# A change to a kernel

A Trainium2 kernel in raw Bass. Each change is traced through the code before it is run; then its result is given, and at the end why.

## The inputs

From the reference program:

~~~python
kernel_name = 'mk_perceiver_d2_seqx_r8_da69f1'
~~~

The reference program's inputs, by name, type and shape:

~~~text
x: float32 [2, 128, 128]
ctx_1024: float32 [2, 2048, 128]
mask_Bx1xSxS2_ff0: float32 [2, 1, 128, 2048]
L0_xattn_wq: float32 [128, 16, 8]
L0_xattn_wk: float32 [128, 16, 8]
L0_xattn_wv: float32 [128, 16, 8]
L0_xattn_wo: float32 [16, 8, 128]
L0_attn_W_dq: float32 [64, 128]
L0_attn_W_uq: float32 [128, 64]
L0_attn_W_dkv: float32 [64, 128]
L0_attn_W_uk: float32 [128, 64]
L0_attn_W_uv: float32 [128, 64]
L0_attn_W_o: float32 [128, 128]
L0_ffn_W: float32 [8, 128, 128]
L0_ffn_b: float32 [8, 128]
L0_ffn_logits: float32 [8]
L0_ffn_u: float32 [8]
L1_xattn_Wq: float32 [128, 128]
L1_xattn_Wk: float32 [128, 128]
L1_xattn_Wv: float32 [128, 128]
L1_xattn_Wo: float32 [128, 128]
L1_xattn_bo: float32 [128]
L1_attn_attn_w: float32 [384, 128]
L1_attn_attn_b: float32 [384]
L1_attn_out_w: float32 [128, 128]
L1_attn_out_b: float32 [128]
L1_ffn_router_weight: float32 [16, 128]
L1_ffn_e_bias: float32 [16]
L1_ffn_gate_w: float32 [16, 64, 128]
L1_ffn_up_w: float32 [16, 64, 128]
L1_ffn_down_w: float32 [16, 128, 64]
L1_ffn_sh_gate_w: float32 [128, 128]
L1_ffn_sh_up_w: float32 [128, 128]
L1_ffn_sh_down_w: float32 [128, 128]
~~~

## The kernel

This version passes the check below. Parts that the changes do not touch are left out, as marked.

~~~python
from contextlib import ExitStack
import numpy as np
import concourse.bass as bass
from concourse import mybir
F32 = mybir.dt.float32
BF16 = mybir.dt.bfloat16
U16 = mybir.dt.uint16
U32 = mybir.dt.uint32
I32 = mybir.dt.int32
ALU = mybir.AluOpType
ACT = mybir.ActivationFunctionType
AX = mybir.AxisListType
P = 128
B = 2
H = 16
HD = P // H
SK = 2048
NP = H // 2
NN = NP * B
KB = SK // P
PARTS = 3
# ... lines 22 to 26 left out
VP = 32
U = 4
E = 16
FB = E * 64 // P
FB1 = FB + 1
GROUPS = 4
SCALE = float(HD) ** -0.5
BIG = 3.0e38
BIGHALF = 2.0e38
EPS = 1e-5
ROUTED_SCALE = 2.5
# ... lines 38 to 53 stand in the diff
def perceiver_kernel(nc, packA, packB, packC, packR, packM, ffnW, ffnb, mask, ctxT, selq_d, rep_d, out):
    with ExitStack() as ctx:
        def sb(name, shape, dt=F32):
            return ctx.enter_context(nc.sbuf_tensor(name, shape, dt))
        sems = {}
        def S(name):
            if name not in sems:
                sems[name] = ctx.enter_context(nc.semaphore(name))
            return sems[name]
        bank = ctx.enter_context(nc.psum_tensor("bank", [P, 8, 512], F32))
        kscr = nc.dram_tensor("k_scratch", (2, B, PARTS, H, HD, SK), BF16, kind="Internal").ap()
        wA = sb("wA", [P, PK_A_W])
        wB = sb("wB", [P, PK_B_W])
        wC = sb("wC", [64, PK_C_W])
# ... lines 68 to 71 left out
        selq = sb("selq", [P, PARTS * NP * P], BF16)
        rep = sb("rep", [E, FB * P])
        ident_b = sb("ident_b", [P, P], BF16)
        two_ident = sb("two_ident", [P, 2, P])
# ... lines 76 to 78 left out
        kpair = [sb(f"kpair{i}", [P, SK], BF16) for i in range(U)]
        vpair = [sb(f"vpair{i}", [P, KB, VP]) for i in range(2)]
        q_f = sb("q_f", [P, B * P])
# ... lines 82 to 98 left out
        y0 = sb("y0", [P, B])
        yt = sb("yt", [P, B])
# ... lines 101 to 110 stand in the diff
        o_flat = sb("o_flat", [P, B, 512])
        s_mx = sb("s_mx", [P, 8, 4])
        s_rec = sb("s_rec", [P, B, H])
        att = sb("att", [P, B, P])
        attT = sb("attT", [P, B * P])
        w_g = sb("w_g", [P, P])
        w_gT = sb("w_gT", [P, P])
        k_effT = sb("k_effT", [64, P])
        v_eff = sb("v_eff", [64, P])
        wk_eff = sb("wk_eff", [P, P])
        wv_eff = sb("wv_eff", [P, P])
        gum = sb("gum", [1, 64])
# ... lines 123 to 125 left out
        flag_f = sb("flag_f", [P, 2])
        flag_i = sb("flag_i", [1, 1], I32)
        ones_col = sb("ones_col", [P, 1])
# ... lines 129 to 149 left out
        def B_(k, w=P):
            return wB[:, PK_B[k]:PK_B[k] + w]
        def C_(k):
            return wC[:, PK_C[k]:PK_C[k] + P]
        def R_(k, w=P):
            return wR[0:1, PK_R[k]:PK_R[k] + w]
        ident = A_("ident")
        ones_row = R_("ones")
        sel_o = B_("sel_o", 18).rearrange("p (a c) -> p a c", a=2)
        WK = [A_("wk0"), B_("wk1")]
        WV = [A_("wv0"), B_("wv1")]
        WQ = [A_("wq0"), B_("wq1")]
        WO = [A_("wo0"), B_("wo1")]
# ... lines 163 to 171 stand in the diff
            sp.dma_start(wA[:, :], packA).then_inc(S("in_A"), 16)
# ... lines 173 to 185 stand in the diff
                                     kparts[:, kp, b * SK:(b + 1) * SK]).then_inc(S(f"k_stored{b}"), 16)
            def load_k(l, p, b, u):
                for a in range(2):
                    row = a * HOFF
                    for kp in range(PARTS):
                        times = K_TIMES[kp]
                        src = kscr[l, b, kp, bass.ds(p * 2 + a, 1), :, :].rearrange("h d t -> (h d) t")
                        src = src.unsqueeze(0).to_broadcast([times, HD, SK])
                        sp.dma_start(kpair[u][row:row + times * HD, :], src).then_inc(S(f"k_loaded{u}"), 16)
                        row += times * HD
            def cross_k(l):
                for b in range(B):
                    sp.wait_ge(S(f"k_stored{b}"), 16 * PARTS * (l + 1))
                for n in range(3):
# ... lines 200 to 205 stand in the diff
                        load_k(l, i * 2 + (u + 3) // 2, (u + 3) % B, (u + 3) % U)
                sp.wait_ge(S("b_done"), 8 * (NN * l + 12))
                load_k(l, NP - 1, 1, 3)
            store_k(0)
            sp.wait_ge(S("k_ones"), U)
            cross_k(0)
            sp.dma_start(wM[:, :], packM).then_inc(S("in_M"), 16)
            sp.dma_start(rep[:, :], rep_d).then_inc(S("in_M"), 16)
            store_k(1)
            sp.wait_ge(S("idx"), 1)
            idx = sp.value_load(gidx[0:1, 0:1], min_val=0, max_val=7)
            sp.dma_start(wsel[:, :], ffnW[bass.ds(idx, 1), :, :]).then_inc(S("in_sel"), 16)
            sp.dma_start(bsel[:, :], ffnb[bass.ds(idx, 1), :]).then_inc(S("in_sel"), 16)
            cross_k(1)
            sp.wait_ge(S("y_ready"), 2)
            sp.dma_start(out.rearrange("b t d -> t b d"), x).then_inc(S("out_done"), 16)
            sp.wait_ge(S("out_done"), 16)
        @block.gpsimd
        def _(pool):
# ... lines 225 to 237 stand in the diff
            def prep_k(l, c):
                pool.wait_ge(S("k_mid"), 8 * l + c + 1)
                cols = slice(c * 512, (c + 1) * 512)
                pool.tensor_tensor(kparts[:, 2, cols], k_rest[c % 2][:, :], kparts[:, 1, cols], ALU.subtract) \
                    .then_inc(S("k_low"), 1)
            def cross_v(l):
                pool.wait_ge(S("v_copied"), 8 * (l + 1))
# ... lines 245 to 250 left out
                with pool.Fori(0, 4) as i:
                    for u in range(U):
                        W = KB * VW
                        src = vl[:, bass.ds(i * (U * W) + u * W, W)].rearrange("p (k w) -> p k w", w=VW)
                        one(i * U + u, src, u)
            def causal(l):
                for w in range(8):
                    pool.wait_ge(S("s_copied"), 8 * l + w + 1)
                    v = s_sb[:, w, :].rearrange("p (h k) -> p h k", h=4)
# ... lines 260 to 271 stand in the diff
            pool.wait_ge(S("v_pair"), NN)
# ... lines 273 to 285 stand in the diff
            norm("n5")
            for f in range(FB):
                pool.wait_ge(S("f_inner"), f + 1)
                pool.wait_ge(S("f_weight"), f // 2 + 1)
                pool.tensor_tensor(f_h[:, f, :], f_h[:, f, :], f_c[:, f, :], ALU.mult).then_inc(S("f_scaled"), 1)
        @block.scalar
        def _(act):
# ... lines 293 to 298 left out
            def copy(dst, src, scale=1.0):
                return act.activation(dst, src, ACT.Copy, scale=scale)
            def prep_k(l, c):
                k = 8 * l + c
                act.wait_ge(S("k_proj"), k + 1)
                if l and c % 4 == 0:
                    act.wait_ge(S(f"k_stored{c // 4}"), 16 * PARTS)
                copy(kparts[:, 0, c * 512:(c + 1) * 512], bank[:, k_bank(l, c), :]).then_inc(S("k_high"), 1)
            def prep_v(l, c):
                act.wait_ge(S("v_proj"), 8 * l + c + 1)
                b, kb = c // 4, (c % 4) * 4
                copy(v_all[l][:, :, b, kb:kb + 4, 0:16].rearrange("p a k w -> p k a w"),
                     bank[:, v_bank(l, c), :].rearrange("p (k a w) -> p k a w", k=4, a=NP)).then_inc(S("v_copied"), 1)
            def norm(ph):
                act.wait_ge(S(f"{ph}_xnTp"), 1)
                copy(xnT[:, :], bank[:, 0, 0:256]).then_inc(S(f"{ph}_xnT"), 1)
            def query(l):
                act.wait_ge(S("q_proj"), l + 1)
                copy(q_f[:, :], bank[:, 1, 0:256], SCALE).then_inc(S("q_f"), 1)
                act.wait_ge(S("q_f"), l + 1)
                copy(q_parts[:, 0, :], q_f[:, :]).then_inc(S("q_high"), 1)
            def cross(l):
# ... lines 321 to 330 left out
                def take_o(n, u):
                    act.wait_ge(S("pv_done"), n * 4 + (C_PV + 4 * g0))
                    copy(o_sb[(u + 1) % 2][:, :], bank[:, 7, 0:256]).then_inc(S("o_taken"), 1)
# ... lines 334 to 360 left out
                with act.Fori(0, 3) as i:
                    for v in range(1, U + 1):
                        body(i * U + v, v, True, True)
                for v in range(1, U):
                    n = 12 + v
                    body(n, v, n + 3 < NN, n + 1 < NN, n - 14 if n >= 14 else None)
# ... lines 367 to 375 stand in the diff
                copy(v32[:, :, :, 0:HD], bank[:, 3, 0:256].rearrange("p (b h d) -> p b h d", b=B, d=HD)) \
# ... lines 377 to 385 stand in the diff
                    copy(pT[:, w, :], bank[:, w % 2, :]).then_inc(S("p_copied1"), 1)
# ... lines 387 to 394 stand in the diff
                        p_copy(w - 5)
# ... lines 396 to 402 stand in the diff
            act.wait_ge(S("in_R"), 16)
            link(act.activation(gum[:, 0:8], R_("u", 8), ACT.Ln))
            act.activation(gum[:, 8:16], gum[:, 0:8], ACT.Ln, scale=-1.0).then_inc(S("gum_ln"), 1)
            act.wait_ge(S("gum_shift"), 1)
# ... lines 407 to 432 stand in the diff
            norm("n5")
            act.wait_ge(S("r_logits"), 1)
# ... lines 435 to 443 left out
            copy(combT[:, :], bank[0:E, 2, 0:256]).then_inc(S("combT"), 1)
# ... lines 445 to 451 left out
        def _(dve):
# ... lines 453 to 463 left out
            V.memset(ones_col[:, :], 1.0).then_inc(S("exp_done"), C_EXP)
            V.memset(r_gs[:, :, :], -BIG).then_inc(S("o_div"), C_DIV)
# ... lines 466 to 472 stand in the diff
                for b in range(B):
# ... lines 474 to 481 stand in the diff
                link(V.tensor_scalar(yt[:, :], yt[:, :], -0.5, 1.5, ALU.mult, ALU.add))
                link(V.tensor_tensor(rstd[:, :], yt[:, :], y0[:, :], ALU.mult))
# ... lines 484 to 489 stand in the diff
                dve.wait_ge(S("k_high"), k + 1)
                if k >= 2:
                    dve.wait_ge(S("k_low"), k - 1)
                V.tensor_tensor(k_rest[c % 2][:, :], bank[:, k_bank(l, c), :], kparts[:, 0, cols], ALU.subtract) \
                    .then_inc(S("k_rest1"), 1)
                dve.wait_ge(S("k_rest1"), k + 1)
                V.tensor_copy(kparts[:, 1, cols], k_rest[c % 2][:, :]).then_inc(S("k_mid"), 1)
            def query(l):
                dve.wait_ge(S("q_high"), l + 1)
                link(V.tensor_tensor(q_rest[:, :], q_f[:, :], q_parts[:, 0, :], ALU.subtract))
                link(V.tensor_copy(q_parts[:, 1, :], q_rest[:, :]))
                V.tensor_tensor(q_parts[:, 2, :], q_rest[:, :], q_parts[:, 1, :], ALU.subtract) \
                    .then_inc(S("q_split"), 1)
            def cross(l):
# ... lines 504 to 509 left out
                def rows(n, u):
# ... lines 511 to 519 left out
                def divide(n, off, b):
                    ps = bank[:, 6, 256:256 + 18].rearrange("p (a c) -> p a c", a=2)
                    dve.wait_ge(S("o_heads"), n + 16 * l)
                    V.reciprocal(o_rec[:, :], ps[:, :, HD]).then_inc(S("o_rec"), 1)
# ... lines 524 to 537 left out
                for n in range(3):
                    for w in range(4):
                        maxima(n, n, w)
                    if n < 2:
                        rows(n, n)
                with dve.Fori(0, 3) as i:
                    for v in range(1, U + 1):
                        body(i * U + v, v, i, True, True)
                for v in range(1, U):
                    n = 12 + v
# ... lines 548 to 555 stand in the diff
                link(last)
# ... lines 557 to 571 stand in the diff
                        .then_inc(S("s_max"), 1)
                def s_sub(w):
                    dve.wait_ge(S("s_max"), 8 * l + w + 1)
                    v = s_sb[:, w, :].rearrange("p (h k) -> p h k", h=4)
                    V.tensor_tensor(v, v, s_mx[:, w, :].unsqueeze(2).to_broadcast([P, 4, P]), ALU.subtract) \
                        .then_inc(S("s_sub"), 1)
                def p_copy(w):
                    dve.wait_ge(S("p_trans"), 8 * l + w + 1)
                    V.tensor_copy(pT[:, w, :], bank[:, w % 2, :]).then_inc(S("p_copied0"), 1)
# ... lines 581 to 589 stand in the diff
                    dve.wait_ge(S("o_back"), 2 * l + b + 1)
                    o = bank[:, 5 + b, :].rearrange("p (h w) -> p h w", w=VP)
                    link(V.reciprocal(s_rec[:, b, :], o[:, :, HD]))
                    V.tensor_tensor(att[:, b, :].rearrange("p (h d) -> p h d", h=H), o[:, :, 0:HD],
                                    s_rec[:, b, :].unsqueeze(2).to_broadcast([P, H, HD]), ALU.mult) \
                        .then_inc(S("att"), 1)
                dve.wait_ge(S("att"), 2 * l + 2)
                if l == 0:
                    link(V.tensor_tensor(x[:, :, :], att[:, :, :], x[:, :, :], ALU.add))
                else:
                    dve.wait_ge(S("att_out"), 1)
                    link(V.tensor_tensor(x[:, :, :], bank[:, 4, 0:256].rearrange("p (b d) -> p b d", b=B), x[:, :, :],
                                         ALU.add))
            dve.wait_ge(S("in_R"), 16)
# ... lines 604 to 646 stand in the diff
            self_attention(1)
            norm("n5")
            dve.wait_ge(S("r_exp"), 1)
            link(V.tensor_scalar(r_e[:, :, :], r_e[:, :, :], 1.0, None, ALU.add))
            link(V.reciprocal(r_sc[:, :, :], r_e[:, :, :]))
            link(V.tensor_tensor(r_scb[:, :, :], r_sc[:, :, :],
                                 bank[:, 1, 64:64 + E].unsqueeze(1).to_broadcast([P, B, E]), ALU.add))
            g4 = r_scb[:, :, :].rearrange("p b (g k) -> p (b g) k", k=4)
            V.tensor_tensor(r_six[:, :, 0:3], g4[:, :, 0:3], g4[:, :, 1:4], ALU.add)
            V.tensor_tensor(r_six[:, :, 3:5], g4[:, :, 0:2], g4[:, :, 2:4], ALU.add)
# ... lines 657 to 683 left out
            V.tensor_tensor(comb[:, :, :], r_mr2[:, :, :], r_sum[:, :].unsqueeze(2).to_broadcast([P, B, E]),
                            ALU.mult).then_inc(S("comb"), 1)
            for f in range(FB1 + 1):
                if f < FB1:
# ... lines 688 to 690 left out
                    V.scalar_tensor_tensor(f_a[:, f % 2, :], f_t[:, f, :], 1.0, bank[:, 3 + f % 4, 0:256],
                                           ALU.add, ALU.mult).then_inc(S("f_silu"), 1)
# ... lines 693 to 697 left out
            for b in range(B):
                dve.wait_ge(S("down_done"), 1)
                V.tensor_tensor(x[:, b, :], bank[:, b, 0:P], x[:, b, :], ALU.add).then_inc(S("y_ready"), 1)
        @block.tensor
        def _(pe):
            T = nc.tensor
            def mm(out_, lhsT, rhs, start=True, stop=True, **kw):
                return T.matmul(out_, lhsT=lhsT, rhs=rhs, start=start, stop=stop, **kw)
            def prep_k(l, c):
# ... lines 707 to 719 stand in the diff
                last.then_inc(S("v_proj"), 1)
            def norm(ph):
                for b in range(B):
                    pe.wait_ge(S(f"{ph}_xn"), b + 1)
                    last = T.transpose(bank[:, 0, b * P:(b + 1) * P], xn[:, b, :], ident)
                last.then_inc(S(f"{ph}_xnTp"), 1)
                pe.wait_ge(S(f"{ph}_xnT"), 1)
            def query(l):
                mm(bank[:, 1, 0:256], WQ[l], xnT[:, :]).then_inc(S("q_proj"), 1)
            def cross(l, masked):
                g0 = NN * l
                def put(p_off, b, done, extra=None):
# ... lines 732 to 737 left out
                    last.then_inc(S(done), 1)
# ... lines 739 to 743 left out
                def a_unit(n, u, w):
                    if w == 0:
                        pe.wait_ge(S("qm_put"), n + (g0 + 1))
                        pe.wait_ge(S(f"k_loaded{u % U}"), (n - u % U) * 24 + 96 * (g0 // U + 1))
# ... lines 748 to 825 left out
                for k in range(4):
# ... lines 827 to 835 left out
                    if k < 3:
                        m, w = ahead[2 * k + 1]
                        a_unit(m, m, w)
                pe.wait_ge(S("qm_put"), g0 + 4)
                put_exp(1, p_of(0, 1), 1)
                with pe.Fori(0, 3) as i:
                    for v in range(1, U + 1):
                        body(i * U + v, v, i, True, True, True)
                for v in range(1, U):
                    n = 12 + v
# ... lines 846 to 848 left out
            def cross_out(l):
                pe.wait_ge(S("o_div"), 16 * (l + 1) + C_DIV)
                pe.wait_ge(S("max_done"), 4 * NN * (l + 1))
                if l == 0:
                    pe.wait_ge(S("k_rest1"), 8 + 3)
                for b in range(B):
# ... lines 855 to 888 stand in the diff
                        pe.wait_ge(S(f"p_copied{w % 2}"), 4 * l + w // 2)
                    for h in range(4):
                        last = T.transpose(bank[:, w % 2, h * P:(h + 1) * P], s_sb[:, w, h * P:(h + 1) * P], ident)
                    last.then_inc(S("p_trans"), 1)
                def values(w):
# ... lines 894 to 900 stand in the diff
                    pe.wait_ge(S("o_flat"), 2 * l + b + 1)
                    for g in range(4):
# ... lines 903 to 914 stand in the diff
                        transposes(w - 4)
                        if w >= 5:
# ... lines 917 to 920 left out
                if l:
                    pe.wait_ge(S("att"), 4)
                    for b in range(B):
                        last = T.transpose(bank[:, 3, b * P:(b + 1) * P], att[:, b, :], ident)
                    last.then_inc(S("attT_p"), 1)
                    pe.wait_ge(S("attT"), 1)
                    for b in range(B):
                        mm(bank[:, 4, b * P:(b + 1) * P], attT[:, b * P:(b + 1) * P], B_("aoT"), stop=False)
                        last = mm(bank[:, 4, b * P:(b + 1) * P], ones_row, R_("bout"), start=False)
                    last.then_inc(S("att_out"), 1)
            pe.wait_ge(S("in_A"), 16)
# ... lines 932 to 953 stand in the diff
            pe.wait_ge(S("q_split"), 1)
            pe.wait_ge(S("in_selq"), 16)
            pe.wait_ge(S("m_zero"), 2)
            pe.wait_ge(S("v_copied"), 8)
            pe.wait_ge(S("idents"), 1)
            entries = pe.value_load(flag_i[0:1, 0:1], min_val=0, max_val=P * B * SK)
            with pe.If(entries > 0):
                cross(0, True)
# ... lines 962 to 984 stand in the diff
            cross_out(1)
            norm("n4")
            self_attention(1)
            norm("n5")
            for b in range(B):
                mm(bank[:, 1, b * E:(b + 1) * E], xnT[:, b * P:(b + 1) * P], B_("router", E))
            mm(bank[:, 1, 64:64 + E], ones_row, R_("ebias", E)).then_inc(S("r_logits"), 1)
# ... lines 992 to 1032 left out
def constants():
    one = np.uint16(0x3F80)
    selq = np.zeros((P, PARTS, NP, P), np.uint16)
    for h in range(H):
        for s, (_, qp) in enumerate(SLOTS):
            for d in range(HD):
                selq[h * HD + d, qp, h // 2, (h % 2) * HOFF + s * HD + d] = one
    sel_o = np.zeros((P, 2, 9), np.float32)
    for t in range(4):
        for a in range(2):
            for d in range(HD):
# ... lines 1044 to 1060 stand in the diff
                            f["L0_xattn_wv"].reshape(P, P), f["L0_xattn_wo"].reshape(P, P), ident], axis=1)
    aw = f["L1_attn_attn_w"].reshape(H, 3, HD, P)
    ab = f["L1_attn_attn_b"].reshape(H, 3, HD)
    aq, ak, av = (aw[:, i].reshape(P, P).T for i in range(3))
# ... lines 1065 to 1071 stand in the diff
                            f["L1_ffn_e_bias"], np.ones(P, np.float32)])[None, :]
    down = np.concatenate([f["L1_ffn_down_w"].transpose(0, 2, 1).reshape(E * 64, P), f["L1_ffn_sh_down_w"].T], axis=0)
    packM = np.concatenate([f["L1_ffn_gate_w"].reshape(E * 64, P).T, f["L1_ffn_sh_gate_w"].T,
                            f["L1_ffn_up_w"].reshape(E * 64, P).T, f["L1_ffn_sh_up_w"].T,
                            down.reshape(FB1, P, P).transpose(1, 0, 2).reshape(P, FB1 * P)], axis=1)
    ctxT = f["ctx_1024"].reshape(B * SK, P).T
    ins = dict(packA=packA, packB=packB, packC=packC, packR=packR, packM=packM, ffnW=f["L0_ffn_W"], ffnb=f["L0_ffn_b"],
               mask=f["mask_Bx1xSxS2_ff0"], ctxT=ctxT, selq_d=selq, rep_d=rep)
# ... lines 1080 to 1089 left out
~~~

## The check

Each version is built for the chip and then run in the instruction-level simulator with its race detector on. The run must end, and the outputs must be finite and agree with the reference within bounds. A version can fail by a data race, a semaphore race, a deadlock, NaN or inf, wrong values, a read of memory that it has not written, or a refusal by the build. The simulator fills memory that was never written with NaN and refuses most reads of bytes that still belong to an earlier tile.

## Change 1, to the kernel above

~~~diff
--- before.py
+++ after.py
@@ -38,16 +38,16 @@
 PK_A = dict(x=0, wq0=256, wk0=384, wv0=512, wo0=640, ident=768)
 PK_A_W = 896
 PK_B = dict(wk1=0, wv1=128, wq1=256, wo1=384, w_oT=512, w_uv=640, w_uk=704, aq=768, ak=896, av=1024,
-            aoT=1152, router=1280, hsel=1296, sel_o=1300, bq=1318, bk=1319)
-PK_B_W = 1320
+            aoT=1152, router=1280, hsel=1296, qsel=1300, sel_o=1304, bq=1322, bk=1323)
+PK_B_W = 1324
 PK_C = dict(w_dq=0, w_uqT=128, w_dkv=256)
 PK_C_W = 384
 PK_R = dict(u=0, logits=8, bo1=16, bv=144, bout=272, ebias=400, ones=416)
 PK_R_W = 544
 PK_M = dict(gate=0, up=1152, down=2304)
 PK_M_W = 3456
-K1_BANK = (0, 1, 2, 3, 4, 5, 4, 3)
-K1_UNIT = 2
+K1_BANK = (0, 1, 2, 3, 2, 3, 2, 3)
+SUB_POOL = (1, 3, 5)
 C_EXP = 4
 C_PV = 16
 C_DIV = 2
@@ -101,10 +101,9 @@
         rstd = sb("rstd", [P, B])
         xn = sb("xn", [P, B, P])
         xnT = sb("xnT", [P, B * P])
-        qT = sb("qT", [P, B * P])
-        kT = sb("kT", [P, B * P])
         dead_v = v_all[0][:, :, :, :, :].rearrange("p a b k w -> p (a b k w)")
         kexp = dead_v[:, 0:B * 4 * P].rearrange("p (b j k) -> p b j k", b=B, j=4)
+        qexp = dead_v[:, B * 4 * P + B * H * VP:2 * B * 4 * P + B * H * VP].rearrange("p (b g q) -> p b g q", b=B, g=4)
         v32 = dead_v[:, B * 4 * P:B * 4 * P + B * H * VP].rearrange("p (b h w) -> p b h w", b=B, h=H)
         s_sb = sb("s_sb", [P, 2 * 4, 512])
         pT = mask_s[:, :, :].rearrange("p b (w n) -> p (b w) n", n=512)
@@ -163,9 +162,9 @@
         def r_bank(k):
             return 2 if k % 2 else 7
         def k_bank(l, c):
-            return K1_BANK[c] if l else 6 + c % 2
+            return K1_BANK[c] if l else 4 + c % 4
         def v_bank(l, c):
-            return 7 if l else 4 + c % 2
+            return 7 - c % 2 if l else 2 + c % 2
         block = ctx.enter_context(nc.Block())
         @block.sync
         def _(sp):
@@ -173,13 +172,12 @@
             for c in range(4):
                 sp.dma_start(ctxT_s[:, c * 1024:(c + 1) * 1024], ctxT[:, c * 1024:(c + 1) * 1024]) \
                     .then_inc(S(f"in_ctx{c}"), 16)
-            sp.dma_start(selq[:, :].bitcast(U16), selq_d).then_inc(S("in_selq"), 16)
-            sp.dma_start(wB[:, :], packB).then_inc(S("in_B"), 16)
-            sp.dma_start(wC[:, :], packC).then_inc(S("in_C"), 16)
             for b in range(B):
                 sp.dma_start(mask_s[:, b, :], mask[b, 0, :, :]).then_inc(S("in_mask"), 16)
             def store_k(l):
                 for b in range(B):
+                    if l == 0 and b:
+                        sp.dma_start(selq[:, :].bitcast(U16), selq_d).then_inc(S("in_selq"), 16)
                     sp.wait_ge(S("k_low"), 8 * l + 4 * b + 4)
                     for kp in range(PARTS):
                         sp.dma_start(kscr[l, b, kp, :, :, :],
@@ -200,6 +198,9 @@
                     if l:
                         sp.wait_ge(S("b_done"), 8 * (NN * l + n - 3))
                     load_k(l, n // B, n % B, n)
+                    if l == 0 and n == 1:
+                        sp.dma_start(wB[:, :], packB).then_inc(S("in_B"), 16)
+                        sp.dma_start(wC[:, :], packC).then_inc(S("in_C"), 16)
                 with sp.Fori(0, 3) as i:
                     for u in range(U):
                         sp.wait_ge(S("b_done"), i * 32 + (8 * (NN * l + u) + 1))
@@ -225,13 +226,8 @@
             pool.memset(mhalf[:, :], -0.5).then_inc(S("mhalf"), 1)
             for i in range(2):
                 pool.memset(vpair[i][:, :, :], 0.0).then_inc(S("v_zero"), 1)
-            for i in range(U):
+            for i in range(U // 2):
                 pool.memset(kpair[i][:, :], 1.0).then_inc(S("k_ones"), 1)
-            pool.wait_ge(S("in_A"), 16)
-            pool.tensor_copy(ident_b[:, :], ident)
-            for a in range(2):
-                last = pool.tensor_copy(two_ident[:, a, :], ident)
-            last.then_inc(S("idents"), 1)
             def norm(ph):
                 pool.wait_ge(S(f"{ph}_var"), 1)
                 pool.tensor_tensor(y0[:, :], ve[:, :], mhalf[:, :], ALU.pow).then_inc(S(f"{ph}_y0"), 1)
@@ -260,12 +256,20 @@
                     pool.affine_select(out=v, in_=v, compare_op=ALU.is_ge, fill=(-BIG if l == 0 else -10000.0),
                                        base=0, pattern=[[0, 4], [-1, P]], channel_multiplier=1) \
                         .then_inc(S("s_masked"), 1)
-                    if l == 0 and w == K1_UNIT:
-                        prep_k(1, 7)
+                    if w - 1 in SUB_POOL:
+                        pool.wait_ge(S("s_max"), 8 * l + w)
+                        v = s_sb[:, w - 1, :].rearrange("p (h k) -> p h k", h=4)
+                        pool.tensor_tensor(v, v, s_mx[:, w - 1, :].unsqueeze(2).to_broadcast([P, 4, P]),
+                                           ALU.subtract).then_inc(S("s_sub_pool"), 1)
             pool.wait_ge(S("mhalf"), 1)
             norm("n0")
             for c in range(8):
                 prep_k(0, c)
+            pool.wait_ge(S("in_A"), 16)
+            pool.tensor_copy(ident_b[:, :], ident)
+            for a in range(2):
+                last = pool.tensor_copy(two_ident[:, a, :], ident)
+            last.then_inc(S("idents"), 1)
             cross_v(0)
             for c in range(4):
                 prep_k(1, c)
@@ -273,13 +277,14 @@
             pool.memset(v32, 0.0).then_inc(S("v32_zero"), 1)
             pool.wait_ge(S("v32_zero"), 1)
             pool.memset(v32[:, :, :, HD:HD + 1], 1.0).then_inc(S("v32_ones"), 1)
+            norm("n1")
+            causal(0)
+            norm("n2")
             for c in range(4, 6):
                 prep_k(1, c)
-            norm("n1")
-            prep_k(1, 6)
-            causal(0)
-            norm("n2")
             norm("n3")
+            for c in range(6, 8):
+                prep_k(1, c)
             cross_v(1)
             norm("n4")
             causal(1)
@@ -367,9 +372,6 @@
                 take_o(NN, 0)
                 act.wait_ge(S("oT_p"), l + 1)
                 copy(oT[:, :], bank[:, 0, 0:256]).then_inc(S("oT"), 1)
-                if l == 0:
-                    for c in range(4, 7):
-                        prep_k(1, c)
             def self_attention(l):
                 act.wait_ge(S("v_self"), l + 1)
                 act.wait_ge(S("v32_ones"), 1)
@@ -377,9 +379,13 @@
                     .then_inc(S("v32"), 1)
                 def s_copy(w):
                     act.wait_ge(S("s_done"), 8 * l + w + 1)
-                    copy(s_sb[:, w, :], bank[:, 4 + w % 4, :]).then_inc(S("s_copied"), 1)
+                    copy(s_sb[:, w, :], bank[:, 4 + w % 3, :]).then_inc(S("s_copied"), 1)
                 def s_exp(w):
-                    act.wait_ge(S("s_sub"), 8 * l + w + 1)
+                    done = sum(k in SUB_POOL for k in range(w + 1))
+                    if w in SUB_POOL:
+                        act.wait_ge(S("s_sub_pool"), len(SUB_POOL) * l + done)
+                    else:
+                        act.wait_ge(S("s_sub"), (8 - len(SUB_POOL)) * l + w + 1 - done)
                     act.activation(s_sb[:, w, :], s_sb[:, w, :], ACT.Exp).then_inc(S("s_exp"), 1)
                 def p_copy(w):
                     act.wait_ge(S("p_trans"), 8 * l + w + 1)
@@ -387,8 +393,6 @@
                 for w in range(8 + 6):
                     if w < 8:
                         s_copy(w)
-                    if l == 0 and w == K1_UNIT:
-                        prep_k(1, 7)
                     if 3 <= w < 11:
                         s_exp(w - 3)
                     if w >= 6 and w % 2 == 0:
@@ -396,7 +400,7 @@
                     if w in (10, 13):
                         b = w // 13
                         act.wait_ge(S("pv_self"), 8 * l + 4 * b + 4)
-                        copy(o_flat[:, b, :], bank[:, 2 + 2 * b, :]).then_inc(S("o_flat"), 1)
+                        copy(o_flat[:, b, :], bank[:, 2 + b, :]).then_inc(S("o_flat"), 1)
                 if l:
                     act.wait_ge(S("attT_p"), 1)
                     copy(attT[:, :], bank[:, 3, 0:256]).then_inc(S("attT"), 1)
@@ -407,26 +411,33 @@
             act.activation(gum[:, 24:32], gum[:, 16:24], ACT.Exp).then_inc(S("gum_exp"), 1)
             act.wait_ge(S("gum_sum"), 1)
             act.activation(gum[:, 33:34], gum[:, 32:33], ACT.Ln).then_inc(S("gum_lse"), 1)
-            for c in range(2):
+            prep_k(0, 0)
+            norm("n0")
+            for c in range(1, 4):
                 prep_k(0, c)
-            norm("n0")
             query(0)
-            for c in range(2, 8):
+            for c in range(4, 8):
                 prep_k(0, c)
             for c in range(8):
                 prep_v(0, c)
             cross(0)
+            for c in range(2):
+                prep_v(1, c)
             norm("n1")
             self_attention(0)
-            for c in range(3):
+            for c in range(4, 6):
+                prep_k(1, c)
+            for c in range(2, 4):
                 prep_v(1, c)
             norm("n2")
-            for c in range(3, 6):
+            for c in range(6, 8):
+                prep_k(1, c)
+            for c in range(4, 6):
                 prep_v(1, c)
             norm("n3")
+            query(1)
             for c in range(6, 8):
                 prep_v(1, c)
-            query(1)
             cross(1)
             norm("n4")
             self_attention(1)
@@ -466,7 +477,18 @@
             V.memset(r_top[:, :, :], BIG)
             V.memset(r_top4[:, :, :], BIG).then_inc(S("pv_done"), C_PV)
             dve.wait_ge(S("pv_done"), C_PV)
-            def norm(ph, between=()):
+            def fold(step):
+                dve.wait_ge(S(f"fold{step}"), 1)
+                if step == 1:
+                    V.tensor_copy(w_g[:, :], bank[:, 4, 0:P])
+                    V.tensor_copy(w_gT[:, :], bank[:, 4, P:2 * P])
+                    V.tensor_copy(v_eff[:, :], bank[0:64, 4, 2 * P:3 * P]).then_inc(S("fold1_c"), 1)
+                elif step == 2:
+                    V.tensor_copy(wv_eff[:, :], bank[:, 5, 0:P])
+                    V.tensor_copy(k_effT[:, :], bank[0:64, 5, P:2 * P]).then_inc(S("fold2_c"), 1)
+                else:
+                    V.tensor_copy(wk_eff[:, :], bank[:, 4, 0:P]).then_inc(S("fold3_c"), 1)
+            def norm(ph, before=None, after=None):
                 for b in range(B):
                     last = V.bn_stats(st[:, b, :], x[:, b, :])
                 link(last)
@@ -474,8 +496,8 @@
                     last = V.bn_aggr(mv[:, b, :], st[:, b, :])
                 link(last)
                 V.tensor_scalar(ve[:, :], mv[:, :, 1], EPS, None, ALU.add).then_inc(S(f"{ph}_var"), 1)
-                for c in between:
-                    prep_k(1, c)
+                if before:
+                    before()
                 dve.wait_ge(S(f"{ph}_y0"), 1)
                 link(V.tensor_tensor(yt[:, :], y0[:, :], y0[:, :], ALU.mult))
                 link(V.tensor_tensor(yt[:, :], yt[:, :], ve[:, :], ALU.mult))
@@ -484,6 +506,8 @@
                 for b in range(B):
                     V.tensor_scalar(xn[:, b, :], x[:, b, :], mv[:, b, 0:1], rstd[:, b:b + 1],
                                     ALU.subtract, ALU.mult).then_inc(S(f"{ph}_xn"), 1)
+                if after:
+                    after()
             def prep_k(l, c):
                 k = 8 * l + c
                 cols = slice(c * 512, (c + 1) * 512)
@@ -548,8 +572,7 @@
                     body(n, v, 3, n + 2 < NN, n + 1 < NN, n - 14 if n >= 14 else None)
                 divide(NN, 16 * (NP - 1), 1)
                 if l == 0:
-                    for c in range(4, 6):
-                        prep_k(1, c)
+                    fold(1)
                 for b in range(B):
                     dve.wait_ge(S("o_out"), 2 * l + b + 1)
                     last = V.tensor_tensor(x[:, b, :], bank[:, 1 + b, 0:P], x[:, b, :], ALU.add)
@@ -557,15 +580,16 @@
             def self_attention(l):
                 bk, bq = (B_("bk", 1), B_("bq", 1)) if l else (0.0, 0.0)
                 for b in range(B):
+                    dve.wait_ge(S("q_self"), l + 1)
+                    q = bank[:, 1, b * P:(b + 1) * P].unsqueeze(1).to_broadcast([P, 4, P])
+                    V.scalar_tensor_tensor(qexp[:, b, :, :], q, bq,
+                                           B_("qsel", 4).unsqueeze(2).to_broadcast([P, 4, P]), ALU.add, ALU.mult) \
+                        .then_inc(S("qexp"), 1)
                     dve.wait_ge(S("k_self"), l + 1)
-                    V.scalar_tensor_tensor(kexp[:, b, :, :],
-                                           bank[:, 2, b * P:(b + 1) * P].unsqueeze(1).to_broadcast([P, 4, P]), bk,
+                    k = bank[:, 2, b * P:(b + 1) * P].unsqueeze(1).to_broadcast([P, 4, P])
+                    V.scalar_tensor_tensor(kexp[:, b, :, :], k, bk,
                                            B_("hsel", 4).unsqueeze(2).to_broadcast([P, 4, P]), ALU.add, ALU.mult) \
                         .then_inc(S("kexp"), 1)
-                    if b == 0:
-                        dve.wait_ge(S("q_self"), l + 1)
-                        V.tensor_scalar(qT[:, :], bank[:, 1, 0:256], bq, SCALE, ALU.add, ALU.mult) \
-                            .then_inc(S("qT"), 1)
                 def s_max(w):
                     dve.wait_ge(S("s_masked"), 8 * l + w + 1)
                     V.tensor_reduce(s_mx[:, w, :], s_sb[:, w, :].rearrange("p (h k) -> p h k", h=4), AX.X, ALU.max) \
@@ -581,9 +605,8 @@
                 for w in range(8 + 4):
                     if w < 8:
                         s_max(w)
-                        s_sub(w)
-                    if l == 0 and w == K1_UNIT:
-                        prep_k(1, 7)
+                        if w not in SUB_POOL:
+                            s_sub(w)
                     if w >= 4 and w % 2 == 0:
                         p_copy(w - 4)
                 for b in range(B):
@@ -604,43 +627,37 @@
             link(V.tensor_reduce(gum[:, 34:35], R_("logits", 8), AX.X, ALU.max))
             V.tensor_scalar(gum[:, 16:24], R_("logits", 8), gum[:, 34:35], None, ALU.subtract) \
                 .then_inc(S("gum_shift"), 1)
-            dve.wait_ge(S("gum_exp"), 1)
-            V.tensor_reduce(gum[:, 32:33], gum[:, 24:32], AX.X, ALU.add).then_inc(S("gum_sum"), 1)
+            for i in range(U // 2, U):
+                V.memset(kpair[i][:, :], 1.0).then_inc(S("k_ones"), 1)
+            def gum_sum():
+                dve.wait_ge(S("gum_exp"), 1)
+                V.tensor_reduce(gum[:, 32:33], gum[:, 24:32], AX.X, ALU.add).then_inc(S("gum_sum"), 1)
+            dve.wait_ge(S("in_A"), 16)
+            norm("n0", gum_sum)
             dve.wait_ge(S("gum_lse"), 1)
             link(V.tensor_scalar(gum[:, 36:44], gum[:, 16:24], gum[:, 33:34], None, ALU.subtract))
             dve.wait_ge(S("gum_ln"), 1)
             link(V.tensor_tensor(gum[:, 44:52], gum[:, 36:44], gum[:, 8:16], ALU.subtract))
             link(V.max(gum[:, 52:60], gum[:, 44:52]))
             V.max_index(gidx[:, :], gum[:, 52:60], gum[:, 44:52]).then_inc(S("idx"), 1)
-            dve.wait_ge(S("in_A"), 16)
-            norm("n0")
-            for c in range(2):
+            for c in range(4):
                 prep_k(0, c)
             query(0)
-            for c in range(2, 8):
+            for c in range(4, 8):
                 prep_k(0, c)
             dve.wait_ge(S("in_mask"), 32)
             mflat = mask_s[:, :, :].rearrange("p b t -> p (b t)")
             V.tensor_scalar(v_scratch(s_sb), mflat, 0.0, None, ALU.not_equal, ALU.add, accum_out=flag_f[:, 0:1]) \
                 .then_inc(S("flag_rows"), 1)
-            dve.wait_ge(S("fold1"), 1)
-            V.tensor_copy(w_g[:, :], bank[:, 2, 0:P])
-            V.tensor_copy(w_gT[:, :], bank[:, 2, P:2 * P])
-            V.tensor_copy(v_eff[:, :], bank[0:64, 2, 2 * P:3 * P]).then_inc(S("fold1_c"), 1)
-            dve.wait_ge(S("fold2"), 1)
-            V.tensor_copy(wv_eff[:, :], bank[:, 3, 0:P])
-            V.tensor_copy(k_effT[:, :], bank[0:64, 3, P:2 * P]).then_inc(S("fold2_c"), 1)
-            dve.wait_ge(S("fold3"), 1)
-            V.tensor_copy(wk_eff[:, :], bank[:, 2, 0:P]).then_inc(S("fold3_c"), 1)
             dve.wait_ge(S("flag_sum"), 1)
             V.tensor_copy(flag_i[:, :], bank[0:1, 3, 0:1]).then_inc(S("flag"), 1)
             cross(0)
-            norm("n1", (6,))
+            norm("n1", lambda: fold(2), lambda: fold(3))
             self_attention(0)
-            norm("n2")
+            norm("n2", lambda: prep_k(1, 4), lambda: prep_k(1, 5))
             dve.wait_ge(S("ff_out"), 1)
             link(V.tensor_tensor(x[:, :, :], bank[:, 1, 0:256].rearrange("p (b d) -> p b d", b=B), x[:, :, :], ALU.add))
-            norm("n3")
+            norm("n3", lambda: prep_k(1, 6), lambda: prep_k(1, 7))
             query(1)
             cross(1)
             norm("n4")
@@ -707,13 +724,14 @@
                 k = 8 * l + c
                 if l == 0:
                     pe.wait_ge(S(f"in_ctx{c // 2}"), 16)
-                if c >= 2:
-                    pe.wait_ge(S("k_rest1"), k - 1)
+                free = k - 1 if l else k - 3
+                if free > 0 and c >= (2 if l else 4):
+                    pe.wait_ge(S("k_rest1"), free)
                 mm(bank[:, k_bank(l, c), :], WK[l], ctxT_s[:, c * 512:(c + 1) * 512]).then_inc(S("k_proj"), 1)
             def prep_v(l, c):
                 k = 8 * l + c
-                if l or c >= 2:
-                    pe.wait_ge(S("v_copied"), k if l else k - 1)
+                if c >= 2:
+                    pe.wait_ge(S("v_copied"), k - 1)
                 for i in range(4):
                     last = mm(bank[:, v_bank(l, c), i * P:(i + 1) * P],
                               ctxT_s[:, c * 512 + i * P:c * 512 + (i + 1) * P], WV[l])
@@ -855,34 +873,42 @@
                     last = T.transpose(bank[:, 0, b * P:(b + 1) * P], onorm[:, b, :], ident)
                 last.then_inc(S("oT_p"), 1)
                 if l == 0:
-                    for c in range(4, 6):
-                        prep_k(1, c)
+                    pe.wait_ge(S("in_B"), 16)
+                    pe.wait_ge(S("in_C"), 16)
+                    mm(bank[:, 4, 0:P], C_("w_dq"), C_("w_uqT"))
+                    mm(bank[:, 4, P:2 * P], C_("w_uqT"), C_("w_dq"))
+                    mm(bank[0:64, 4, 2 * P:3 * P], B_("w_uv", 64), B_("w_oT")).then_inc(S("fold1"), 1)
                 pe.wait_ge(S("oT"), l + 1)
                 for b in range(B):
                     last = mm(bank[:, 1 + b, 0:P], oT[:, b * P:(b + 1) * P], WO[l], stop=(l == 0))
                     if l:
                         last = mm(bank[:, 1 + b, 0:P], ones_row, R_("bo1"), start=False)
                     last.then_inc(S("o_out"), 1)
+                if l == 0:
+                    pe.wait_ge(S("fold1_c"), 1)
+                    mm(bank[:, 5, 0:P], C_("w_dkv"), v_eff[:, :])
+                    mm(bank[0:64, 5, P:2 * P], B_("w_uk", 64), w_gT[:, :]).then_inc(S("fold2"), 1)
             def self_attention(l):
                 wq, wk, wv = (B_("aq"), B_("ak"), B_("av")) if l else (w_g[:, :], wk_eff[:, :], wv_eff[:, :])
-                mm(bank[:, 2, 0:256], wk, xnT[:, :]).then_inc(S("k_self"), 1)
                 mm(bank[:, 1, 0:256], wq, xnT[:, :]).then_inc(S("q_self"), 1)
                 if l == 0:
-                    pe.wait_ge(S("k_rest1"), 8 + 7)
+                    pe.wait_ge(S("fold3_c"), 1)
+                mm(bank[:, 2, 0:256], wk, xnT[:, :]).then_inc(S("k_self"), 1)
+                if l == 0:
+                    pe.wait_ge(S("k_rest1"), 8 + 4)
                 for b in range(B):
                     last = mm(bank[:, 3, b * P:(b + 1) * P], xnT[:, b * P:(b + 1) * P], wv, stop=(l == 0))
                     if l:
                         last = mm(bank[:, 3, b * P:(b + 1) * P], ones_row, R_("bv"), start=False)
                 last.then_inc(S("v_self"), 1)
-                pe.wait_ge(S("qT"), l + 1)
                 def scores(w):
                     b, g = w // 4, w % 4
-                    rows = slice(g * 32, (g + 1) * 32)
+                    pe.wait_ge(S("qexp"), 2 * l + b + 1)
                     pe.wait_ge(S("kexp"), 2 * l + b + 1)
-                    if w >= 4:
-                        pe.wait_ge(S("s_copied"), 8 * l + w - 3)
-                    mm(bank[:, 4 + g, :], qT[rows, b * P:(b + 1) * P],
-                       kexp[rows, b, :, :].rearrange("p j k -> p (j k)")).then_inc(S("s_done"), 1)
+                    if w >= 3:
+                        pe.wait_ge(S("s_copied"), 8 * l + w - 2)
+                    mm(bank[:, 4 + w % 3, :], qexp[:, b, g, :],
+                       kexp[:, b, :, :].rearrange("p j k -> p (j k)")).then_inc(S("s_done"), 1)
                 def transposes(w):
                     pe.wait_ge(S("s_exp"), 8 * l + w + 1)
                     if w >= 2:
@@ -894,7 +920,7 @@
                     b, g = w // 4, w % 4
                     pe.wait_ge(S(f"p_copied{w % 2}"), 4 * l + w // 2 + 1)
                     for t in range(4):
-                        last = mm(bank[t * 32:(t + 1) * 32, 2 + 2 * b, g * P:(g + 1) * P], v32[:, b, 4 * g + t, :],
+                        last = mm(bank[t * 32:(t + 1) * 32, 2 + b, g * P:(g + 1) * P], v32[:, b, 4 * g + t, :],
                                   pT[:, w, t * P:(t + 1) * P])
                     last.then_inc(S("pv_self"), 1)
                 def back(b):
@@ -903,12 +929,8 @@
                         last = T.transpose(bank[:, 5 + b, g * P:(g + 1) * P], o_flat[:, b, g * P:(g + 1) * P], ident)
                     last.then_inc(S("o_back"), 1)
                 for w in range(8 + 4):
-                    if w < 2:
-                        for g in range(4):
-                            scores(4 * w + g)
-                    if l == 0 and w == 0:
-                        pe.wait_ge(S("v32"), 1)
-                        prep_k(1, 7)
+                    if w < 8:
+                        scores(w)
                     if w >= 4:
                         if w == 4:
                             pe.wait_ge(S("v32"), l + 1)
@@ -932,22 +954,13 @@
             for c in range(2):
                 prep_k(0, c)
             norm("n0")
+            for c in range(2, 4):
+                prep_k(0, c)
             query(0)
-            for c in range(2, 8):
+            for c in range(4, 8):
                 prep_k(0, c)
             for c in range(8):
                 prep_v(0, c)
-            pe.wait_ge(S("in_B"), 16)
-            pe.wait_ge(S("in_C"), 16)
-            mm(bank[:, 2, 0:P], C_("w_dq"), C_("w_uqT"))
-            mm(bank[:, 2, P:2 * P], C_("w_uqT"), C_("w_dq"))
-            mm(bank[0:64, 2, 2 * P:3 * P], B_("w_uv", 64), B_("w_oT")).then_inc(S("fold1"), 1)
-            pe.wait_ge(S("fold1_c"), 1)
-            mm(bank[:, 3, 0:P], C_("w_dkv"), v_eff[:, :])
-            mm(bank[0:64, 3, P:2 * P], B_("w_uk", 64), w_gT[:, :]).then_inc(S("fold2"), 1)
-            pe.wait_ge(S("fold2_c"), 1)
-            mm(bank[:, 2, 0:P], C_("w_dkv"), k_effT[:, :]).then_inc(S("fold3"), 1)
-            pe.wait_ge(S("fold3_c"), 1)
             pe.wait_ge(S("flag_rows"), 1)
             mm(bank[0:1, 3, 0:1], flag_f[:, 0:1], ones_col[:, :]).then_inc(S("flag_sum"), 1)
             pe.wait_ge(S("flag"), 1)
@@ -962,23 +975,31 @@
             with pe.Else():
                 cross(0, False)
             cross_out(0)
-            prep_k(1, 6)
+            for c in range(2):
+                prep_v(1, c)
+            pe.wait_ge(S("fold2_c"), 1)
+            mm(bank[:, 4, 0:P], C_("w_dkv"), k_effT[:, :]).then_inc(S("fold3"), 1)
             norm("n1")
             self_attention(0)
-            for c in range(3):
-                prep_v(1, c)
+            for c in range(4, 6):
+                prep_k(1, c)
+            prep_v(1, 2)
+            pe.wait_ge(S("att"), 2)
+            prep_v(1, 3)
             norm("n2")
             pe.wait_ge(S("in_sel"), 32)
             for b in range(B):
                 mm(bank[:, 1, b * P:(b + 1) * P], xnT[:, b * P:(b + 1) * P], wsel[:, :], stop=False)
                 last = mm(bank[:, 1, b * P:(b + 1) * P], ones_row, bsel[:, :], start=False)
             last.then_inc(S("ff_out"), 1)
-            for c in range(3, 6):
+            for c in range(6, 8):
+                prep_k(1, c)
+            for c in range(4, 6):
                 prep_v(1, c)
             norm("n3")
+            query(1)
             for c in range(6, 8):
                 prep_v(1, c)
-            query(1)
             pe.wait_ge(S("q_split"), 2)
             pe.wait_ge(S("v_copied"), 16)
             cross(1, False)
@@ -1044,17 +1065,19 @@
                 sel_o[t * 32 + a * HD + d, a, d] = 1.0
             sel_o[t * 32 + 2 * HD, a, HD] = 1.0
     hsel = np.zeros((P, 4), np.float32)
+    qsel = np.zeros((P, 4), np.float32)
     for h in range(H):
         hsel[h * HD:(h + 1) * HD, h % 4] = 1.0
+        qsel[h * HD:(h + 1) * HD, h // 4] = SCALE
     rep = np.zeros((E, FB * P), np.float32)
     for e in range(E):
         rep[e, e * 64:(e + 1) * 64] = 1.0
-    return selq.reshape(P, PARTS * NP * P), sel_o.reshape(P, 18), hsel, rep
+    return selq.reshape(P, PARTS * NP * P), sel_o.reshape(P, 18), hsel, qsel, rep
 def kernel(**inp):
     import concourse.bacc as bacc
     from concourse.bass_utils import run_bass_kernel_spmd
     f = {k: np.ascontiguousarray(v) for k, v in inp.items()}
-    selq, sel_o, hsel, rep = constants()
+    selq, sel_o, hsel, qsel, rep = constants()
     x = f["x"]
     ident = np.eye(P, dtype=np.float32)
     packA = np.concatenate([x[0], x[1], f["L0_xattn_wq"].reshape(P, P), f["L0_xattn_wk"].reshape(P, P),
@@ -1065,7 +1088,7 @@
     bq, bk, bv = (ab[:, i].reshape(P) for i in range(3))
     packB = np.concatenate([f["L1_xattn_Wk"].T, f["L1_xattn_Wv"].T, f["L1_xattn_Wq"].T, f["L1_xattn_Wo"].T,
                             f["L0_attn_W_o"].T, f["L0_attn_W_uv"], f["L0_attn_W_uk"], aq, ak, av,
-                            f["L1_attn_out_w"].T, f["L1_ffn_router_weight"].T, hsel, sel_o,
+                            f["L1_attn_out_w"].T, f["L1_ffn_router_weight"].T, hsel, qsel, sel_o,
                             bq[:, None], bk[:, None]], axis=1)
     packC = np.concatenate([f["L0_attn_W_dq"], f["L0_attn_W_uq"].T, f["L0_attn_W_dkv"]], axis=1)
     packR = np.concatenate([f["L0_ffn_u"], f["L0_ffn_logits"], f["L1_xattn_bo"], bv, f["L1_attn_out_b"],
~~~

### Trace

1. The diff, in order:
   - PK_B gains qsel (width 1324). K1_BANK becomes (0,1,2,3,2,3,2,3). SUB_POOL is (1,3,5).
   - qT and kT go; qexp is a new view in dead_v.
   - k_bank(0,c) is 4+c%4. v_bank is 2+c%2 for l=0 and 7-c%2 for l=1.
   - SP: selq loads inside store_k(0), and packB and packC load inside cross_k(0) after n=1.
   - Pool: two kpair memsets, idents after prep_k(0), subtractions for SUB_POOL, new places for prep_k(1,4..7).
   - ACT: the s_exp waits, s_copy bank 4+w%3, o_flat bank 2+b, new order.
   - DVE: fold(), norm hooks, qexp, gum_sum inside n0, kpair memsets, fold waits gone from before cross(0).
   - PE: k and v free waits, folds in cross_out, scores through qexp, fold block removed from before flag_sum, new order.
   - Host: qsel is built and packed.

2. Do the K banks of layer 0 hold? For c=4 `free = k - 3` is 1 and bank 4 was last used by c=0. PE waits k_rest1>=1, and that DVE op waited on k_high, so both readers are done. For c=7, free=4 and bank 7 held c=3. For layer 1, c=4 gives k=12 and free=11, and c=5 waits for 12. Bank 2 was read by chunk 2, the 11th k_rest1. These hold.

3. Does n0 deadlock? DVE increments n0_var, then gum_sum waits gum_exp. ACT reaches gum_exp after gum_shift, which DVE issued earlier. ACT's gum_lse waits gum_sum, then come prep_k(0,0) and n0. PE's first two K projections need only in_ctx and in_A. There is no cycle.

4. Do the V banks of layer 0 meet anything? prep_v(0,c) writes banks 2 and 3, with `pe.wait_ge(S("v_copied"), k - 1)` for c>=2. At c=2 the wait is 1. At c=7 it is 6, so chunk 5, the last user of bank 3, is copied. Chunk 7 itself is then in bank 3, and ACT must still read it whole.

5. What does PE do next? The removed block took with it the waits in_B, in_C, fold1_c, fold2_c and fold3_c. The following lines are now `pe.wait_ge(S("flag_rows"), 1)` and `mm(bank[0:1, 3, 0:1], flag_f[:, 0:1], ones_col[:, :])`. This writes partition 0, column 0 of bank 3. Does flag_rows imply v_copied>=8? DVE raises it after prep_k(0,7), in_mask>=32 and one tensor_scalar into s_sb. Its last link to ACT is k_high>=8, and ACT issues that before any prep_v(0,c). Pool's k_low says nothing about V either.

6. Does a later wait help? `pe.wait_ge(S("v_copied"), 8)` comes after `pe.wait_ge(S("flag"), 1)`, behind the matmul. So ACT's prep_v(0,7), which copies `bank[:, v_bank(l, c), :]` with v_bank=3 and partitions 0 to 127, is unordered with PE's write into the same word. DVE's `V.tensor_copy(flag_i[:, :], bank[0:1, 3, 0:1])` likewise has no order against that ACT read in the same bank and quadrant. The Trainium skill's PSUM page says engines are to be kept apart by bank × quadrant, reads against reads included. Before the change V used banks 4 and 5, so flag_sum in bank 3 did not meet it. The wide DVE pass may make the matmul late in practice, but nothing enforces that.

7. What else depended on in_B? `sel_o = B_("sel_o", 18)` lies in wB. Its result shape matches `bank[:, 6, 256:256 + 18]` read by divide under o_heads, so cross(0) appears to use it. packB is now issued by SP after the load for n=1, while PE's in_B wait stands only in cross_out(0), after cross. The k_loaded counts are increments of other DMAs. The DMA page states that two DMAs through one engine are not ordered, so they do not stand for packB. The o_heads matmul is in the left-out PE body, so this second finding rests on an unseen line and ranks below step 6.

8. Fold banks: fold1 uses bank 4 in cross_out, fold2 uses bank 5 after fold1_c, and fold3 uses bank 4 after fold2_c. DVE runs fold(2) and fold(3) inside n1 around the xn writes, while PE issues fold3 before waiting for n1_xn. No cycle. PE waits fold3_c before using wk_eff.

9. Self-attention banks: scores use 4, 5 and 6. At w=3 the wait is s_copied>=8l+1, so bank 4 is free, and at w=7 it is 8l+5, covering w=4 in bank 5. values(0..3) write bank 2 after kexp for b=1, which scores(4) waited for. values(4..7) write bank 3 after v32. transposes use banks 0 and 1, and qexp for b=1 is already waited for by scores(4). Closed.

10. The sub split: DVE makes five s_sub per layer and Pool three. For w=7, done=3, so ACT waits 5l+8-3=5l+5. For w=5 it waits s_sub_pool>=3l+3. Pool subtracts w=5 at its w=6 after s_max>=8l+6. s_sb and s_mx are SBUF, legal for GpSimd. DVE s_sub waits s_max for its own read. Counts agree.

11. qexp spans 2048 to 3072 of dead_v (1024 for kexp, then 1024 for v32). v_all[0] holds at least NP*B*KB*16=4096 elements, so it fits. Its product over 128 rows with the other heads zeroed by qsel equals the old 32-row product when kexp carries h%4 and qexp h//4 with SCALE. The bias enters before the factor. Values agree.

12. Later V banks: prep_v(1,3) writes bank 6 after att>=2, which follows o_back's reads. prep_v(1,2) takes bank 7 after v_copied>=9. These close.

13. Weighing: the certain fault is the bank 3 pair of step 6, PE's flag matmul against ACT's copy of V chunk 7, present in the dependency graph on every schedule and met before cross(0). The packB load against sel_o is a second likely one. No deadlock, count error or shape error was found. The forecast is a data race.

Verdict before the run: it fails with a data race (chance of passing: 5 in 100).

### Result

The version failed with a data race.

~~~text
PsumBankConflict: PSUM bank conflict (core 0): PE WRITE(bank) and the earlier Activation READ(bank) both use PSUM bank 3, partitions 0-31, and nothing orders them: the earlier instruction is Activation instruction #24 and engine PE is only synchronized with Activation instructions through #22.
Prior Instruction I-836 : ACT Activation wait:S[v_proj]>=8 out=[dt.float32@v_all0_set+476:[[4352, 128], [17, 4], [544, 8], [1, 16]]] in=[dt.float32@bank_set+1536:[[4096, 128], [1, 512]], 0, 1, 0] func=ActivationFunctionType.Copy  update:S[v_copied]++1
Current Instruction I-2748 :  PE Matmult wait:S[flag_rows]>=1 out=[dt.float32@bank_set+1536:[[4096, 1], [1, 1]]] in=[dt.float32@ones_col_set:[[1, 128], [1, 1]], dt.float32@flag_f_set:[[2, 128], [1, 1]]] start_tensor_calc=True stop_tensor_calc=True tile_size=(128, 32) tile_position=(0, 0)  update:S[flag_sum]++1
~~~

## Trying a fix

Step 6 found this: PE I-2748 writes bank 3 after `flag_rows`, while Activation #24, I-836, the copy after `v_proj`>=8, is unordered. `v_copied`>=8 must precede the matmul. Step 7's packB gap is mended too: `WK[1]`, likely read inside `cross(0)`, lies in `wB`.

~~~diff
--- before.py
+++ after.py
@@ -962,4 +962,5 @@
             for c in range(8):
                 prep_v(0, c)
+            pe.wait_ge(S("v_copied"), 8)
             pe.wait_ge(S("flag_rows"), 1)
             mm(bank[0:1, 3, 0:1], flag_f[:, 0:1], ones_col[:, :]).then_inc(S("flag_sum"), 1)
@@ -968,5 +969,5 @@
             pe.wait_ge(S("in_selq"), 16)
             pe.wait_ge(S("m_zero"), 2)
-            pe.wait_ge(S("v_copied"), 8)
+            pe.wait_ge(S("in_B"), 16)
             pe.wait_ge(S("idents"), 1)
             entries = pe.value_load(flag_i[0:1, 0:1], min_val=0, max_val=P * B * SK)
~~~

The eighth `v_copied` increment comes from I-836, so the flag matmul follows it, and DVE's flag read follows through `flag_sum`. The new `in_B` wait cannot block: SP issues packB after K stores and loads that need nothing PE does after the flag. No count changes, and chunks of layer 1 raise `v_copied` only later. The remaining risk is a further hidden fault in the large reordering, mostly around left-out lines. Chance of passing: 78 in 100.

The patched version deadlocked.

~~~text
DeadlockException: Deadlock detected!
simulate(): machine quiescent with 58 timeline(s) still parked — deadlock:
  core 0 I-1276: parked on SemWait { wait: SyncWait { sync_type: semaphore, id: 158, ant_name: Some("k_proj"), wait_mode: sem_ge_imm, wait_value: Some(15), wait_reg: None }, receive_overhead_ns: 8 }
  core 0 I-1278: parked on DeviceAcquire { device: Engine { engine: Activation, component: WAIT_STAGE }, role: OTHER, parts: DeviceParts { mask: 65535, mode: 0 } }
  core 0 I-1280: parked on DeviceAcquire { device: Engine { engine: Activation, component: WAIT_STAGE }, role: OTHER, parts: DeviceParts { mask: 65535, mode: 0 } }
  core 0 I-1282: parked on DeviceAcquire { device: Engine { engine: Activation, component: WAIT_STAGE }, role: OTHER, parts: DeviceParts { mask: 65535, mode: 0 } }
[cut]
~~~

### A second try, on top of the first

The bank 3 conflict is gone, and a fault it hid shows. In the message, cut after four entries, I-1276 waits `k_proj`>=15: ACT in `prep_k(1, 6)`. PE projects that chunk only behind `in_sel`>=32. SP issues both `in_sel` loads after `store_k(1)`, whose second half waits `k_low`>=16. Pool's sixteenth subtraction needs chunk 7, which PE projects later still; the change moved chunks 6 and 7 behind the feed-forward step, closing the cycle. PE alone cannot break it, because DVE splits those chunks in `norm("n3")`, after `ff_out`. The loads must precede the `k_low`>=16 wait while chunks 6 and 7 stay behind the feed-forward step. Their `idx` comes before DVE's `prep_k(0, 0)`. Between the halves, after `k_low`>=12, they start as late as the cycle allows.

~~~diff
--- before.py
+++ after.py
@@ -179,4 +179,9 @@
                     if l == 0 and b:
                         sp.dma_start(selq[:, :].bitcast(U16), selq_d).then_inc(S("in_selq"), 16)
+                    if l and b:
+                        sp.wait_ge(S("idx"), 1)
+                        idx = sp.value_load(gidx[0:1, 0:1], min_val=0, max_val=7)
+                        sp.dma_start(wsel[:, :], ffnW[bass.ds(idx, 1), :, :]).then_inc(S("in_sel"), 16)
+                        sp.dma_start(bsel[:, :], ffnb[bass.ds(idx, 1), :]).then_inc(S("in_sel"), 16)
                     sp.wait_ge(S("k_low"), 8 * l + 4 * b + 4)
                     for kp in range(PARTS):
@@ -214,8 +219,4 @@
             sp.dma_start(rep[:, :], rep_d).then_inc(S("in_M"), 16)
             store_k(1)
-            sp.wait_ge(S("idx"), 1)
-            idx = sp.value_load(gidx[0:1, 0:1], min_val=0, max_val=7)
-            sp.dma_start(wsel[:, :], ffnW[bass.ds(idx, 1), :, :]).then_inc(S("in_sel"), 16)
-            sp.dma_start(bsel[:, :], ffnb[bass.ds(idx, 1), :]).then_inc(S("in_sel"), 16)
             cross_k(1)
             sp.wait_ge(S("y_ready"), 2)
~~~

`in_sel` now needs only `idx` and `k_low`>=12, both reached before PE's feed-forward step. PE can then raise `ff_out`, project chunks 6 and 7, and let DVE and Pool bring `k_low` to 16 for the second store. The counts stay the same. The risk is that `wsel` or `bsel`, allocated in left-out lines, likely has its own space but might share bytes still in use at the earlier load; a later hidden race is also possible. Chance of passing: 80 in 100.

The patched version passed the check.

The runs confirm both cures: the bank 3 conflict and then the deadlock went. The patched version was not run on a chip. It gives up the overlap of the flag matmul with the last V copy, and of the start of `cross(0)` with packB. The `in_B` wait rests on a guess at left-out lines, and no run tested it alone. "`v_copied`>=8 must precede the matmul" holds only while the flag stays in bank 3; a free bank would also serve. Likewise "The loads must precede the `k_low`>=16 wait" holds only while SP issues them; another engine's queue that does not stand behind that wait could issue them too.

## Why change 1 failed

The rule for the first fault is the PSUM page's: engines must be kept apart by bank × quadrant. Before the change V used banks 4 and 5, and the last printed user of bank 3 before the flag was fold2, released by `fold2_c`. If the two accesses overlap on a chip, it reports PSUM_COLLISION and the reader mostly gets wrong data. A matmul that lands before the copy would also replace one V value. Whether they overlap was not run.

The rule for the second fault is program order on one queue: a wait holds back every later DMA that its engine issues, so a load that PE needs may not stand behind a wait that needs PE's later work. Before the change PE issued all of layer 1's K projections before its `in_sel` wait, so `store_k(1)` could finish first.

The trace in hindsight. The forecast of a data race was right, and steps 4 to 6 decided it. Step 13 is false in "No deadlock": the first try's run showed the hang that the race had hidden. With the loads behind the second half of `store_k(1)`, `k_low` stops at 14, after chunks 4 and 5. Step 7 rested on left-out lines about who reads `sel_o`. The patched version waits for `in_B` before `cross(0)`, but the runs do not settle whether that wait was needed. The race message settles step 6's PE and ACT pair, not its DVE read.

To carry over. When PSUM banks are reassigned and a block with its waits is removed, check that every later use of each bank is ordered after the last access, read or write, that another engine makes to it. When producers move past a wait on a DMA, check what that DMA's queue waits for first.
